# A change to a kernel

A Trainium2 kernel in Tile for eight cores. Each change is traced through the code before it is run; then its result is given, and at the end why.

## The inputs

From the reference program:

~~~python
kernel_name = 'mk_metaformer_d1_conv_nchw512_42a2f5'
~~~

The reference program's inputs, by name, type and shape, before any split over the cores:

~~~text
x: bfloat16 [16, 512, 32, 32]
L0_conv_w_qkv: bfloat16 [1536, 512]
L0_conv_w_proj: bfloat16 [512, 512]
L0_conv_b_proj: bfloat16 [512]
L0_ffn_fc1_w: bfloat16 [2048, 512]
L0_ffn_fc1_b: bfloat16 [2048]
L0_ffn_fc2_w: bfloat16 [256, 2048]
L0_ffn_fc2_b: bfloat16 [256]
~~~

## The kernel

This version passes the check below.

~~~python
from contextlib import ExitStack
import numpy as np
import concourse.bass as bass
from concourse import mybir
from concourse.libnrt import ArmIdentity, get_dma_mask_from_physical
from concourse.masks import make_identity
F32 = mybir.dt.float32
BF = mybir.dt.bfloat16
AF = mybir.ActivationFunctionType
OP = mybir.AluOpType
AX = mybir.AxisListType
ENG = mybir.EngineType
CORES = ("core_a", "core_b", "hbm")
C = 512
N = 1024
NCH = 2
CT = N // NCH
CF = CT // 2
def input_shard_spec():
    return {
        "x": (CORES, None, None, None),
        "L0_conv_w_proj": (CORES, None),
        "L0_ffn_fc1_w": (CORES, None),
        "L0_ffn_fc2_w": (None, CORES),
    }
def _interp_tables():
    pos = np.linspace(0.0, 1.0, C, dtype=np.float32) * np.float32(C // 2 - 1)
    i0 = np.clip(np.floor(pos).astype(np.int32), 0, C // 2 - 2)
    w = (pos - i0).astype(np.float32)
    wa = w.copy()
    wb = (1.0 - w).astype(np.float32)
    wa[0], wb[0] = 1.0, 0.0
    wa[C - 1], wb[C - 1] = 0.0, 1.0
    return np.broadcast_to(np.stack([wa, wb])[None], (128, 2, C)).copy()
def kernel(tc, ins, outs):
    nc = tc.nc
    out = outs[0].rearrange("b (p k) h w -> b p k (h w)", k=4)
    xin = ins["x"].rearrange("b (p k) h w -> b p k (h w)", k=4)
    groups = [list(range(8))]
    phys = {ArmIdentity(i, n=128).logical: ArmIdentity(i, n=128).pa for i in range(128)}
    tabs = nc.inline_tensor(_interp_tables(), name="interp_tab")
    stage = nc.dram_tensor("stage", [7 * NCH, 2, 128, 2 * CT], BF)
    with (
        tc.sbuf_pool(name="const", bufs=1) as cp,
        tc.sbuf_pool(name="big", bufs=1) as bp,
        tc.sbuf_pool(name="work", bufs=2) as wp,
        tc.psum_pool(name="pa", bufs=4) as pa,
        tc.psum_pool(name="pk", bufs=2) as pk,
    ):
        bstack = ExitStack()
        sp = bstack.enter_context(tc.sbuf_pool(name="startup", bufs=1))
        wn = sp.tile([128, 12, C], BF, name="wn")
        wq = ins["L0_conv_w_qkv"].rearrange("(t p) c -> p t c", p=128)
        xt = [bp.tile([128, 4, N], BF, name=f"xt{b}") for b in range(2)]
        nc.sync.dma_start(out=wn[:, 0:4], in_=wq[:, 0:4])
        nc.scalar.dma_start(out=xt[0][:, :, 0:512], in_=xin[0][:, :, 0:512])
        nc.sync.dma_start(out=wn[:, 8:12], in_=wq[:, 8:12])
        nc.scalar.dma_start(out=xt[0][:, :, 512:1024], in_=xin[0][:, :, 512:1024])
        f1n = sp.tile([128, 2, C], BF, name="f1n")
        nc.sync.dma_start(out=f1n[:], in_=ins["L0_ffn_fc1_w"].rearrange("(t p) c -> p t c", p=128))
        tab = sp.tile([128, 2, C], F32, name="tab")
        nc.sync.dma_start(out=tab[:], in_=tabs[:])
        nc.sync.dma_start(out=wn[:, 4:8], in_=wq[:, 4:8])
        f2n = sp.tile([128, 2, 256], BF, name="f2n")
        nc.sync.dma_start(out=f2n[:], in_=ins["L0_ffn_fc2_w"].rearrange("(p m) h -> p m h", m=2))
        pjn = sp.tile([64, C], BF, name="pjn")
        nc.sync.dma_start(out=pjn[:], in_=ins["L0_conv_w_proj"][:, :])
        bpj = cp.tile([128, 4], BF, name="bpj")
        nc.sync.dma_start(out=bpj[:], in_=ins["L0_conv_b_proj"].rearrange("(p k) -> p k", k=4))
        b1n = cp.tile([16, 128], BF, name="b1n")
        nc.sync.dma_start(out=b1n[:], in_=ins["L0_ffn_fc1_b"].rearrange("(m p) -> m p", p=128))
        b2n = cp.tile([128, 2], BF, name="b2n")
        nc.sync.dma_start(out=b2n[:], in_=ins["L0_ffn_fc2_b"].rearrange("(p m) -> p m", m=2))
        nc.sync.dma_start(out=xt[1][:], in_=xin[1])
        ident = cp.tile([128, 128], BF, name="ident")
        make_identity(nc, ident[:])
        ones = cp.tile([128, 128], BF, name="ones")
        nc.gpsimd.memset(ones[:], 1.0)
        ones32 = cp.tile([128, 128], F32, name="ones32")
        nc.gpsimd.memset(ones32[:], 1.0)
        scr = cp.tile([128, 2], F32, name="scr")
        mhalf = cp.tile([128, 8], F32, name="mhalf")
        nc.gpsimd.memset(mhalf[:], -0.5)
        bd = [cp.tile([128, 4, 128], BF, name=f"bd{b}") for b in range(2)]
        for b in range(2):
            nc.gpsimd.memset(bd[b][:], 0.0)
        wT = cp.tile([128, 4, 3 * C], BF, name="wT")
        rs = cp.tile([128, 12], F32, name="rs")
        def wsum(t, eng):
            if eng is nc.vector:
                rm = wp.tile([128, 1], F32, name="rm")
                nc.vector.tensor_reduce(rm[:], wn[:, t], AX.X, OP.add)
                nc.vector.tensor_scalar(rs[:, t:t + 1], rm[:], 1.0 / C, None, OP.mult)
            else:
                junk = sp.tile([128, C], BF, name="junk", bufs=2)
                nc.scalar.activation(junk[:], wn[:, t], AF.Copy, scale=1.0 / C, accum_out=rs[:, t:t + 1])
        def wsub(t):
            nc.vector.tensor_scalar(wn[:, t], wn[:, t], rs[:, t:t + 1], None, OP.subtract)
        def wtr(g):
            pt = pa.tile([128, 4, 2, 128], BF, name="a")
            for j in range(2):
                for k in range(4):
                    nc.tensor.transpose(pt[:, k, j], wn[:, 2 * g + j, k::4], ident[:])
            dst = wT[:, :, 256 * g:256 * g + 256]
            src = pt[:].rearrange("p k j d -> p k (j d)")
            if g in (0, 4):
                nc.vector.tensor_copy(dst, src)
            else:
                nc.scalar.copy(dst, src)
        mine = sp.tile([128, 1280], BF, name="mine")
        every = cp.tile([128, 8, 1280], BF, name="every")
        pm = cp.tile([128, 128], BF, name="pm")
        qid = cp.tile([128, 128], BF, name="qid")
        b1 = cp.tile([128, 16], F32, name="b1")
        b2 = cp.tile([128, 2], F32, name="b2")
        bp32 = cp.tile([128, 4], F32, name="bp32")
        def shared_prep():
            fA = sp.tile([128, 2, C + 2], F32, name="fA")
            fB = sp.tile([128, 2, C + 2], F32, name="fB")
            w1 = sp.tile([128, 2, 256], F32, name="w1")
            nc.gpsimd.memset(fA[:, :, 0:1], 0.0)
            nc.gpsimd.memset(fB[:, :, C:C + 1], 0.0)
            for t in range(2):
                nc.gpsimd.tensor_tensor(fA[:, t, 1:C + 1], f1n[:, t], tab[:, 0], OP.mult)
                nc.gpsimd.tensor_tensor(fB[:, t, 0:C], f1n[:, t], tab[:, 1], OP.mult)
            return fA, fB, w1
        def shared_adds(fA, fB, w1):
            nc.gpsimd.tensor_tensor(w1[:], fA[:, :, 0:C:2], fA[:, :, 1:C:2], OP.add)
            nc.gpsimd.tensor_tensor(w1[:], w1[:], fB[:, :, 1:C:2], OP.add)
            nc.gpsimd.tensor_tensor(w1[:], w1[:], fB[:, :, 2:C + 2:2], OP.add)
        def shared_prep2(fA, fB, w1):
            w1b = sp.tile([128, 2, 256], BF, name="w1b")
            f1s = sp.tile([128, 2], F32, name="f1s")
            nc.vector.tensor_reduce(f1s[:], w1[:], AX.X, OP.add)
            f1m = sp.tile([128, 2], F32, name="f1m")
            nc.vector.tensor_scalar(f1m[:], f1s[:], 1.0 / 256, None, OP.mult)
            for t in range(2):
                nc.vector.tensor_scalar(w1b[:, t], w1[:, t], f1m[:, t:t + 1], 0.5, OP.subtract, OP.mult)
            return w1b
        def shared_gather(w1b):
            pw = pa.tile([128, 1024], BF, name="a")
            for t in range(2):
                for j in range(2):
                    o = (t * 2 + j) * 128
                    nc.tensor.transpose(pw[:, o:o + 128], w1b[:, t, j::2], ident[:])
                    nc.tensor.transpose(pw[:, 512 + o:512 + o + 128], f2n[:, j, 128 * t:128 * t + 128], ident[:])
            nc.vector.tensor_copy(mine[:, 0:512], pw[:, 0:512])
            nc.vector.tensor_scalar(mine[:, 512:1024], pw[:, 512:1024], 0.5, None, OP.mult)
            pw2 = pa.tile([128, 4, 64], BF, name="a")
            for k in range(4):
                nc.tensor.transpose(pw2[:, k], pjn[:, 128 * k:128 * k + 128], ident[0:64, 0:64])
            nc.vector.tensor_copy(mine[:, 1024:1280], pw2[:].rearrange("p k o -> p (k o)"))
            with tc.collective(replica_groups=groups, shared_outs=[every[:]], sems=1) as cc:
                inc = cc.remote_dma_broadcast_einops(every[:], mine[:], remote_sem=cc.sems[0], repeat="R p f -> S p R f")
                cc.wait_inc(cc.sems[0], inc, acquire=[every[:]])
        def consts():
            pb = pa.tile([128, 16], BF, name="a")
            nc.tensor.transpose(pb[:], b1n[:], ident[0:16, 0:16])
            nc.vector.tensor_copy(b1[:], pb[:])
            nc.vector.tensor_scalar(b2[:], b2n[:], 0.5, None, OP.mult)
            nc.vector.tensor_copy(bp32[:], bpj[:])
            iv = ident[:].rearrange("p (f t) -> p f t", t=2)
            pv = pm[:].rearrange("p (f t) -> p f t", t=2)
            nc.vector.tensor_tensor(pv[:, :, 0:1], iv[:, :, 0:1], iv[:, :, 1:2], OP.subtract)
            nc.vector.tensor_tensor(pv[:, :, 1:2], iv[:, :, 1:2], iv[:, :, 0:1], OP.subtract)
            nc.vector.tensor_scalar(pm[:], pm[:], 0.5, None, OP.mult)
            nc.vector.tensor_scalar(qid[:], ident[:], -0.25, None, OP.mult)
        def w1T(h, j):
            o = ((h % 2) * 2 + j) * 128
            return every[:, h // 2, o:o + 128]
        def w2T(h, m):
            o = 512 + ((h % 2) * 2 + m) * 128
            return every[:, h // 2, o:o + 128]
        def pjT(pair):
            return every[:, :, 1024 + 64 * pair:1024 + 64 * pair + 64]
        def rsqrt_small(st, eps, tag):
            mv = wp.tile([128, 2, 4], F32, name=f"mv{tag}")
            nc.vector.tensor_scalar(mv[:], st[:], 1.0 / C, None, OP.mult)
            var = wp.tile([128, 4], F32, name=f"var{tag}")
            nc.vector.tensor_tensor(var[:], mv[:, 0], mv[:, 0], OP.mult)
            nc.vector.tensor_tensor(var[:], mv[:, 1], var[:], OP.subtract)
            nc.vector.tensor_scalar(var[:], var[:], 0.0, eps, OP.max, OP.add)
            r = wp.tile([128, 4], F32, name=f"r{tag}", bufs=4)
            nc.gpsimd.tensor_tensor(r[:], var[:], mhalf[:, 0:4], OP.pow)
            return r, mv
        r1 = {}
        xrt = {}
        sq1, rbs1, std = {}, {}, {}
        def SQ(b, i, ks_=(0, 2)):
            s = slice(512 * i, 512 * i + 512)
            if 0 in ks_:
                sq1[b, i] = wp.tile([128, 4, 512], BF, name="sq", bufs=2)
            sq = sq1[b, i]
            for k in ks_:
                if b == 0 and k == 2:
                    nc.vector.tensor_tensor(sq[:, 2:4], xt[b][:, 2:4, s], xt[b][:, 2:4, s], OP.mult)
                else:
                    nc.scalar.activation(sq[:, k:k + 2], xt[b][:, k:k + 2, s], AF.Square)
        def ST(b, i):
            sq = sq1[b, i]
            st = pa.tile([128, 2, 4], F32, name="a")
            for t in range(4):
                for k in range(4):
                    nc.tensor.matmul(st[:, 0, t:t + 1], lhsT=xt[b][:, k, 512 * i + 128 * t:512 * i + 128 * t + 128],
                                     rhs=ones[:, 0:1], start=k == 0, stop=k == 3)
            for t in range(4):
                for k in range(4):
                    nc.tensor.matmul(st[:, 1, t:t + 1], lhsT=sq[:, k, 128 * t:128 * t + 128],
                                     rhs=ones[:, 0:1], start=k == 0, stop=k == 3)
            std[b, i] = st
        def ST2(b, i):
            r1[b, i], _ = rsqrt_small(std[b, i], 1e-6, "a")
        def RBdg(b, i, eng):
            r = r1[b, i]
            dg = wp.tile([128, 4, 128], F32, name="dg", bufs=2)
            for t in range(4):
                eng.tensor_scalar(dg[:, t], ident[:], r[:, t:t + 1], None, OP.mult)
            rbs1[b, i] = dg
        def RB(b, i):
            dg = rbs1[b, i]
            pbt = pa.tile([128, 512], F32, name="a")
            nc.tensor.matmul(pbt[:], lhsT=ones32[:], rhs=dg[:].rearrange("p t n -> p (t n)"), start=True, stop=True)
            if i == 0:
                xrt[b] = bp.tile([128, 4, N], BF, name="xr")
            rbs = wp.tile([128, 512], F32, name="rbs")
            nc.scalar.copy(rbs[:], pbt[:])
            rbs1[b, i] = rbs
        def XR(b, i, k, eng):
            s = slice(512 * i, 512 * i + 512)
            eng.tensor_tensor(xrt[b][:, k, s], xt[b][:, k, s], rbs1[b, i][:], OP.mult)
        qe, vs, ke, ks, qsd, vtd, we = {}, {}, {}, {}, {}, {}, {}
        qpd, vpd, smd = {}, {}, {}
        def Tp(b, t):
            x = xt[b]
            if t == 0:
                qe[b] = bp.tile([128, 8, 512], BF, name="qe")
                vs[b] = bp.tile([128, 8, 512], BF, name="vs")
            xs = [x[:, k, 128 * t:128 * t + 128] for k in range(4)]
            qp = pa.tile([128, 8, 64], F32, name="a")
            for k in range(4):
                nc.tensor.matmul(qp[:].rearrange("p h c -> p (h c)"), lhsT=xs[k], rhs=wT[:, k, 0:512], start=k == 0, stop=k == 3)
            vp = pa.tile([128, 512], F32, name="a")
            for k in range(4):
                nc.tensor.matmul(vp[:], lhsT=xs[k], rhs=wT[:, k, 1024:1536], start=k == 0, stop=k == 3)
            qpd[b, t], vpd[b, t] = qp, vp
        def Td(b, t):
            qp = qpd[b, t]
            mx = wp.tile([128, 8], F32, name="mx")
            nc.vector.tensor_reduce(mx[:], qp[:], AX.X, OP.max)
            qs = wp.tile([128, 8, 64], F32, name="qs", bufs=5)
            nc.vector.tensor_tensor(qs[:], qp[:], mx[:].unsqueeze(2).to_broadcast([128, 8, 64]), OP.subtract)
            qsd[b, t] = qs
        def Ta(b, t):
            nc.scalar.activation(vs[b][:, t], vpd[b, t][:], AF.Copy, scale=r1[b, t // 4][:, t % 4:t % 4 + 1])
        def Ex(b, t):
            nc.scalar.activation(qe[b][:, t], qsd[b, t][:].rearrange("p h c -> p (h c)"), AF.Exp, scale=r1[b, t // 4][:, t % 4:t % 4 + 1])
        def Sm(b, t):
            sm = wp.tile([128, 8], F32, name="sm_")
            nc.vector.tensor_reduce(sm[:], qe[b][:, t].rearrange("p (h c) -> p h c", h=8), AX.X, OP.add)
            nc.vector.reciprocal(sm[:], sm[:])
            vh = vs[b][:, t].rearrange("p (h c) -> p h c", h=8)
            nc.gpsimd.tensor_tensor(vh, vh, sm[:].unsqueeze(2).to_broadcast([128, 8, 64]), OP.mult)
        def T(b, t, ex=True):
            Tp(b, t)
            if ex and t:
                Ex(b, t - 1)
            Td(b, t)
            Ta(b, t)
            if ex and t:
                Sm(b, t - 1)
        kpd = {}
        def Kp(b, m):
            if m == 0:
                ke[b] = bp.tile([128, 4, N], BF, name="ke")
                ks[b] = wp.tile([128, 4], F32, name="ks")
            kp = pk.tile([128, N], F32, name="k")
            for i in range(2):
                for k in range(4):
                    nc.tensor.matmul(kp[:, 512 * i:512 * i + 512], lhsT=wT[:, k, 512 + 128 * m:640 + 128 * m],
                                     rhs=xrt[b][:, k, 512 * i:512 * i + 512], start=k == 0, stop=k == 3)
            kpd[b, m] = kp
        def Kd(b, m):
            kp = kpd[b, m]
            km = wp.tile([128, 1], F32, name="km")
            nc.vector.tensor_reduce(km[:], kp[:], AX.X, OP.max, negate=True)
            nc.scalar.activation(ke[b][:, m], kp[:], AF.Exp, bias=km[:], accum_out=ks[b][:, m:m + 1])
        def K(b, m):
            Kp(b, m)
            Kd(b, m)
        def QV(b):
            qv = pa.tile([128, 4, 128], F32, name="a")
            for m in range(4):
                for t in range(8):
                    nc.tensor.matmul(qv[:, m], lhsT=qe[b][:, t, 128 * m:128 * m + 128], rhs=vs[b][:, t, 128 * m:128 * m + 128],
                                     start=t == 0, stop=t == 7)
            nc.vector.tensor_copy(bd[b][0:64, :, 0:64], qv[0:64, :, 0:64])
            nc.vector.tensor_copy(bd[b][64:128, :, 64:128], qv[64:128, :, 64:128])
        def WE(b):
            rk = wp.tile([128, 4], F32, name="rk")
            nc.vector.reciprocal(rk[:], ks[b][:])
            we[b] = wp.tile([128, 4, 4, 128], BF, name="we", bufs=1)
            for m in range(4):
                wep = pa.tile([128, 8, 64], F32, name="a")
                nc.tensor.matmul(wep[:], lhsT=bd[b][:, m], rhs=pjT(m), start=True, stop=True)
                src = wep[:].rearrange("d r o -> d (r o)").rearrange("d (p m) -> d m p", m=4)
                if m % 2:
                    nc.scalar.activation(we[b][:, m], src, AF.Copy, scale=rk[:, m:m + 1])
                else:
                    nc.vector.tensor_scalar(we[b][:, m], src, rk[:, m:m + 1], None, OP.mult)
        s2d, sqd, r2d, mrd, lld, based, ecd, rpd = {}, {}, {}, {}, {}, {}, {}, {}
        def Y(b, ch, half):
            n0 = ch * CT
            tt = xt[b][:, :, n0:n0 + CT]
            if half == 0:
                sqd[b, ch] = wp.tile([128, 4, CT], BF, name="sq", bufs=2)
                s2d[b, ch] = wp.tile([128, 2, CT], BF, name="s2")
            sq, s2 = sqd[b, ch], s2d[b, ch]
            for mt in (2 * half, 2 * half + 1):
                yp = pa.tile([128, CT], F32, name="a")
                for m in range(4):
                    nc.tensor.matmul(yp[:], lhsT=we[b][:, m, mt], rhs=ke[b][:, m, n0:n0 + CT], start=m == 0, stop=m == 3)
                nc.vector.scalar_tensor_tensor(tt[:, mt], yp[:], bp32[:, mt:mt + 1], tt[:, mt], OP.add, OP.add)
                if b == 0:
                    nc.scalar.activation(sq[:, mt], tt[:, mt], AF.Square)
                else:
                    nc.vector.tensor_tensor(sq[:, mt], tt[:, mt], tt[:, mt], OP.mult)
            nc.vector.tensor_tensor(s2[:, half], tt[:, 2 * half], tt[:, 2 * half + 1], OP.add)
        def S(b, ch):
            s2, sq = s2d[b, ch], sqd[b, ch]
            st = pa.tile([128, 2, 4], F32, name="a")
            for t in range(4):
                for k in range(2):
                    nc.tensor.matmul(st[:, 0, t:t + 1], lhsT=s2[:, k, 128 * t:128 * t + 128], rhs=ones[:, 0:1], start=k == 0, stop=k == 1)
            for t in range(4):
                for k in range(4):
                    nc.tensor.matmul(st[:, 1, t:t + 1], lhsT=sq[:, k, 128 * t:128 * t + 128], rhs=ones[:, 0:1], start=k == 0, stop=k == 3)
            r2d[b, ch] = rsqrt_small(st, 1e-5, "b")
        def gelu_table():
            nc.scalar.activation(scr[:, 0:1], mhalf[:, 0:1], AF.Gelu)
        def exp_table():
            nc.scalar.activation(scr[:, 1:2], mhalf[:, 0:1], AF.Exp)
        def S2(b, ch):
            r2, mv2 = r2d[b, ch]
            mr = wp.tile([128, 4], F32, name="mr")
            nc.vector.tensor_tensor(mr[:], mv2[:, 0], r2[:], OP.mult)
            dr = wp.tile([128, 4, 128], BF, name="dr", bufs=2)
            dm = wp.tile([128, 4, 128], BF, name="dm", bufs=2)
            for t in range(4):
                nc.vector.tensor_scalar(dr[:, t], ident[:], r2[:, t:t + 1], None, OP.mult)
            for t in range(4):
                nc.vector.tensor_scalar(dm[:, t], pm[:], mr[:, t:t + 1], None, OP.mult)
            r2d[b, ch] = (dr, dm)
        def B(b, ch):
            n0 = ch * CT
            tt = xt[b][:, :, n0:n0 + CT]
            dr, dm = r2d[b, ch]
            s2 = s2d[b, ch]
            bt = pk.tile([128, 2, CT], F32, name="k")
            rp, mp = bt[:, 0], bt[:, 1]
            nc.tensor.matmul(rp, lhsT=ones[:], rhs=dr[:].rearrange("p t n -> p (t n)"), start=True, stop=True)
            nc.tensor.matmul(mp, lhsT=ones[:], rhs=dm[:].rearrange("p t n -> p (t n)"), start=True, stop=True)
            for j in range(2):
                nc.vector.tensor_tensor(s2[:, j], s2[:, j], rp, OP.mult)
            ll = wp.tile([128, 2, CF], BF, name="ll")
            nc.vector.tensor_tensor(ll[:], s2[:, :, 0::2], s2[:, :, 1::2], OP.add)
            lld[b, ch], rpd[b, ch] = ll, (rp, mp)
        def Bm(b, ch):
            tt = xt[b][:, :, ch * CT:ch * CT + CT]
            rp, mp = rpd[b, ch]
            r1b = wp.tile([128, CT], BF, name="r1b")
            nc.scalar.activation(r1b[:], rp, AF.Copy, bias=1.0)
            md = wp.tile([128, CT], BF, name="md")
            nc.scalar.copy(md[:], mp)
            base = wp.tile([128, 2, 4, CF], BF, name="base")
            for k in range(4):
                nc.gpsimd.tensor_tensor(base[:, :, k], tt[:, k].rearrange("p (s n) -> p s n", s=2), r1b[:].rearrange("p (s n) -> p s n", s=2), OP.mult)
            mrd[b, ch], based[b, ch] = md, base
        htd, fod = {}, {}
        HF = CF // 2
        def cols(sub):
            return slice(0, CF) if sub is None else slice(HF * sub, HF * sub + HF)
        def fc2(b, ch, h, sub, ms=(0, 1)):
            for m in ms:
                nc.tensor.matmul(fod[b, ch][:, m, cols(sub)], lhsT=w2T(h, m), rhs=htd[b, ch][:, h, cols(sub)], start=False, stop=h == 15)
        LAG = 2
        def F(b, ch, hs=range(16), sub=None):
            ll, cs_ = lld[b, ch], cols(sub)
            n = cs_.stop - cs_.start
            for h in hs:
                if h == 0:
                    if not sub:
                        htd[b, ch] = wp.tile([128, 16, CF], BF, name="ht", bufs=1)
                        fod[b, ch] = pk.tile([128, 2, 512], F32, name="k")
                    for m in range(2):
                        nc.tensor.matmul(fod[b, ch][:, m, cs_], lhsT=qid[:], rhs=ll[:, m, cs_], start=True, stop=False)
                hp = pa.tile([128, n], F32, name="a")
                for j in range(2):
                    nc.tensor.matmul(hp[:], lhsT=w1T(h, j), rhs=ll[:, j, cs_], start=j == 0, stop=j == 1)
                nc.scalar.activation(htd[b, ch][:, h, cs_], hp[:], AF.Gelu, bias=b1[:, h:h + 1])
                if h >= LAG:
                    fc2(b, ch, h - LAG, sub)
            if h == 15:
                for h in range(16 - LAG, 16):
                    fc2(b, ch, h, sub)
        ed = {}
        def Ra(b, ch, sub=None):
            if not sub:
                ed[b, ch] = wp.tile([128, 2, 2, CF], BF, name="e", bufs=1)
            e = ed[b, ch]
            for s in range(2) if sub is None else (sub,):
                for j in range(2):
                    nc.scalar.activation(e[:, s, j].rearrange("p (f t) -> p f t", t=2),
                                         fod[b, ch][:, j, cols(s)].unsqueeze(2).to_broadcast([128, HF, 2]), AF.Identity, bias=b2[:, j:j + 1])
        def Rd(b, ch, sub=None):
            e, md, base = ed[b, ch], mrd[b, ch], based[b, ch]
            for s in range(2) if sub is None else (sub,):
                mds = md[:, CF * s:CF * s + CF].unsqueeze(1).to_broadcast([128, 2, CF])
                nc.vector.tensor_tensor(e[:, s], e[:, s], mds, OP.subtract)
                bs = base[:, s].rearrange("p (j k) n -> p j k n", j=2)
                for j in range(2):
                    nc.vector.tensor_tensor(bs[:, j], bs[:, j], e[:, s, j].unsqueeze(1).to_broadcast([128, 2, CF]), OP.add)
        def D(b, ch, s):
            n0 = ch * CT + s * CF
            res = based[b, ch]
            q = (b * NCH + ch) * 2 + s
            for arm in tc.SwitchCoreId([ENG.Pool, ENG.SP], n=128):
                rank = arm.logical % 8
                dst = phys[arm.logical - rank]
                def mask(k):
                    return get_dma_mask_from_physical(phys[arm.logical - rank + k].phys, dst.phys)
                def land(k):
                    return stage[(k - 1) * NCH + ch][s] if b == 0 else stg[:, ch, s, k - 1]
                if rank:
                    cs.remote_dma(land(rank), res[:, s].rearrange("p k n -> p (k n)"), remote_sem=cs.sems[q],
                                  pid=dst.pnc, routing_id=dst.rid, dma_engine_mask=mask(rank))
                else:
                    nc.sync.dma_start(out=out[b, :, :, n0:n0 + CF], in_=res[:, s])
                    if q == 0:
                        cs.wait_entry_barrier(synchronizes=[stage[:], stg[:]])
                    cs.wait_inc(cs.sems[q], sum(bin(mask(k)).count("1") for k in range(1, 8)), acquire=[land(k) for k in range(1, 8)])
                    for k in range(1, 8):
                        nc.sync.dma_start(out=out[2 * k + b, :, :, n0:n0 + CF], in_=land(k).rearrange("p (k n) -> p k n", k=4))
        v, g, A = nc.vector, nc.gpsimd, nc.scalar
        with tc.manual_schedule(engines={ENG.PE, ENG.Activation, ENG.DVE, ENG.Pool}):
            wsum(0, A)
            wsum(2, v)
            wsum(1, A)
            wsum(3, A)
            wsub(0)
            wsub(1)
            wsub(2)
            wsub(3)
            SQ(0, 0)
            wtr(0)
            wsum(9, A)
            wtr(1)
            ST(0, 0)
            wsum(11, A)
            wsum(8, v)
            wsub(8)
            wsum(10, v)
            wsub(9)
            wsub(10)
            wsub(11)
            ST2(0, 0)
            wtr(4)
            wtr(5)
            SQ(0, 1)
            T(0, 0)
            RBdg(0, 0, v)
            ST(0, 1)
            fw = shared_prep()
            wsum(4, A)
            T(0, 1)
            ST2(0, 1)
            wsum(5, A)
            T(0, 2)
            shared_adds(*fw)
            RB(0, 0)
            wsub(4)
            wsub(5)
            wsum(6, A)
            T(0, 3)
            wtr(2)
            wsum(7, A)
            RBdg(0, 1, v)
            XR(0, 0, 0, v)
            XR(0, 0, 1, v)
            XR(0, 0, 2, g)
            XR(0, 0, 3, g)
            T(0, 4)
            wsub(6)
            wsub(7)
            RB(0, 1)
            SQ(1, 0, (0,))
            w1b = shared_prep2(*fw)
            T(0, 5)
            wtr(3)
            XR(0, 1, 0, v)
            XR(0, 1, 1, v)
            XR(0, 1, 2, g)
            XR(0, 1, 3, g)
            SQ(1, 0, (2,))
            shared_gather(w1b)
            bstack.close()
            stg = bstack.enter_context(tc.sbuf_pool(name="stgp", bufs=1)).tile([128, NCH, 2, 7, 2 * CT], BF, name="stg")
            T(0, 6)
            SQ(1, 1, (0,))
            K(0, 0)
            T(0, 7)
            SQ(1, 1, (2,))
            ST(1, 0)
            Ex(0, 7)
            K(0, 1)
            ST2(1, 0)
            Sm(0, 7)
            ST(1, 1)
            K(0, 2)
            ST2(1, 1)
            consts()
            K(0, 3)
            RBdg(1, 0, g)
            QV(0)
            T(1, 0)
            WE(0)
            RBdg(1, 1, g)
            Y(0, 0, 0)
            RB(1, 0)
            T(1, 1)
            Y(0, 0, 1)
            RB(1, 1)
            S(0, 0)
            T(1, 2)
            S2(0, 0)
            Y(0, 1, 0)
            B(0, 0)
            Ex(1, 2)
            Y(0, 1, 1)
            Bm(0, 0)
            gelu_table()
            Sm(1, 2)
            S(0, 1)
            with tc.collective(replica_groups=groups, shared_outs=[stage[:], stg[:]], sems=4 * NCH) as cs:
                F(0, 0, hs=range(0, 3))
                T(1, 3, ex=False)
                S2(0, 1)
                F(0, 0, hs=range(3, 5))
                B(0, 1)
                F(0, 0, hs=range(5, 7))
                T(1, 4, ex=False)
                Bm(0, 1)
                F(0, 0, hs=range(7, 10))
                T(1, 5, ex=False)
                for k in range(4):
                    XR(1, 0, k, g)
                F(0, 0, hs=range(10, 13))
                T(1, 6, ex=False)
                for k in range(4):
                    XR(1, 1, k, g)
                F(0, 0, hs=range(13, 16))
                Ra(0, 0)
                exp_table()
                T(1, 7, ex=False)
                Rd(0, 0)
                D(0, 0, 0)
                D(0, 0, 1)
                Ex(1, 3)
                K(1, 0)
                Sm(1, 3)
                Ex(1, 4)
                K(1, 1)
                Sm(1, 4)
                Ex(1, 5)
                Ex(1, 6)
                K(1, 2)
                Sm(1, 5)
                Ex(1, 7)
                Sm(1, 6)
                Sm(1, 7)
                K(1, 3)
                gelu_table()
                F(0, 1, hs=range(0, 3))
                QV(1)
                WE(1)
                F(0, 1, hs=range(3, 4))
                Y(1, 0, 0)
                Y(1, 0, 1)
                F(0, 1, hs=range(4, 7))
                S(1, 0)
                F(0, 1, hs=range(7, 11))
                S2(1, 0)
                F(0, 1, hs=range(11, 14))
                B(1, 0)
                F(0, 1, hs=range(14, 16))
                Ra(0, 1)
                Bm(1, 0)
                F(1, 0, hs=range(0, 6), sub=0)
                Rd(0, 1)
                D(0, 1, 0)
                D(0, 1, 1)
                Y(1, 1, 0)
                F(1, 0, hs=range(6, 11), sub=0)
                Y(1, 1, 1)
                F(1, 0, hs=range(11, 16), sub=0)
                S(1, 1)
                Ra(1, 0, 0)
                F(1, 0, hs=range(0, 4), sub=1)
                Rd(1, 0, 0)
                D(1, 0, 0)
                F(1, 0, hs=range(4, 7), sub=1)
                S2(1, 1)
                F(1, 0, hs=range(7, 12), sub=1)
                B(1, 1)
                F(1, 0, hs=range(12, 16), sub=1)
                Ra(1, 0, 1)
                Bm(1, 1)
                F(1, 1, hs=range(0, 4), sub=0)
                Rd(1, 0, 1)
                D(1, 0, 1)
                F(1, 1, hs=range(4, 16), sub=0)
                Ra(1, 1, 0)
                F(1, 1, hs=range(0, 4), sub=1)
                Rd(1, 1, 0)
                D(1, 1, 0)
                F(1, 1, hs=range(4, 16), sub=1)
                Ra(1, 1, 1)
                Rd(1, 1, 1)
                D(1, 1, 1)
        bstack.close()
~~~

## The check

Each version is built for the chip and then run in the instruction-level simulator with its race detector on. The run must end, and the outputs must be finite and agree with the reference within bounds. A version can fail by a data race, a semaphore race, a deadlock, NaN or inf, wrong values, a read of memory that it has not written, or a refusal by the build. The simulator fills memory that was never written with NaN and refuses most reads of bytes that still belong to an earlier tile. Tile gives a tile its slot at its first write; tiles of one tag take their slots in the order in which the code first writes them, while other ready work may be reordered; a deadlock over slots is found when the kernel is built. The race detector takes semaphore waits and drains, with what follows from them, as order. Queue order serves between TensorE's matmuls and transposes, except in the row-tile case below; on another engine it does not order a compute instruction's write after an earlier compute instruction's read, whatever the distance. It also counts as data races, when nothing orders them, two engines on one PSUM bank and 32-partition quadrant, reads included; two matmuls from different row tiles of one tiling mode into one bank and quadrant; and two Pool instructions in which different Q7 cores both read or both write the same 16 partitions, the cores being counted from each operand's start partition. A wait on an engine's compute instruction covers its earlier compute instructions. Most reads of SBUF or PSUM bytes last written under another tensor's name are refused, padding included.

## Change 1, to the kernel above

~~~diff
--- before.py
+++ after.py
@@ -308,23 +308,24 @@
                 else:
                     nc.vector.tensor_scalar(we[b][:, m], src, rk[:, m:m + 1], None, OP.mult)
         s2d, sqd, r2d, mrd, lld, based, ecd, rpd = {}, {}, {}, {}, {}, {}, {}, {}
-        def Y(b, ch, half):
+        def Y(b, ch, mts):
             n0 = ch * CT
             tt = xt[b][:, :, n0:n0 + CT]
-            if half == 0:
+            if 0 in mts:
                 sqd[b, ch] = wp.tile([128, 4, CT], BF, name="sq", bufs=2)
                 s2d[b, ch] = wp.tile([128, 2, CT], BF, name="s2")
             sq, s2 = sqd[b, ch], s2d[b, ch]
-            for mt in (2 * half, 2 * half + 1):
+            for mt in mts:
                 yp = pa.tile([128, CT], F32, name="a")
                 for m in range(4):
                     nc.tensor.matmul(yp[:], lhsT=we[b][:, m, mt], rhs=ke[b][:, m, n0:n0 + CT], start=m == 0, stop=m == 3)
                 nc.vector.scalar_tensor_tensor(tt[:, mt], yp[:], bp32[:, mt:mt + 1], tt[:, mt], OP.add, OP.add)
-                if b == 0:
+                if b == 0 or (ch == 0 and mt % 2 == 0):
                     nc.scalar.activation(sq[:, mt], tt[:, mt], AF.Square)
                 else:
                     nc.vector.tensor_tensor(sq[:, mt], tt[:, mt], tt[:, mt], OP.mult)
-            nc.vector.tensor_tensor(s2[:, half], tt[:, 2 * half], tt[:, 2 * half + 1], OP.add)
+                if mt % 2:
+                    nc.vector.tensor_tensor(s2[:, mt // 2], tt[:, mt - 1], tt[:, mt], OP.add)
         def S(b, ch):
             s2, sq = s2d[b, ch], sqd[b, ch]
             st = pa.tile([128, 2, 4], F32, name="a")
@@ -364,61 +365,76 @@
             ll = wp.tile([128, 2, CF], BF, name="ll")
             nc.vector.tensor_tensor(ll[:], s2[:, :, 0::2], s2[:, :, 1::2], OP.add)
             lld[b, ch], rpd[b, ch] = ll, (rp, mp)
-        def Bm(b, ch):
-            tt = xt[b][:, :, ch * CT:ch * CT + CT]
+        r1d = {}
+        def Bc(b, ch, dve=False):
             rp, mp = rpd[b, ch]
             r1b = wp.tile([128, CT], BF, name="r1b")
-            nc.scalar.activation(r1b[:], rp, AF.Copy, bias=1.0)
             md = wp.tile([128, CT], BF, name="md")
-            nc.scalar.copy(md[:], mp)
+            if dve:
+                nc.vector.tensor_scalar(r1b[:], rp, 1.0, None, OP.add)
+                nc.vector.tensor_copy(md[:], mp)
+            else:
+                nc.scalar.activation(r1b[:], rp, AF.Copy, bias=1.0)
+                nc.scalar.copy(md[:], mp)
+            r1d[b, ch], mrd[b, ch] = r1b, md
+        def Bb(b, ch):
+            tt = xt[b][:, :, ch * CT:ch * CT + CT]
             base = wp.tile([128, 2, 4, CF], BF, name="base")
+            r1v = r1d[b, ch][:].rearrange("p (s n) -> p s n", s=2)
             for k in range(4):
-                nc.gpsimd.tensor_tensor(base[:, :, k], tt[:, k].rearrange("p (s n) -> p s n", s=2), r1b[:].rearrange("p (s n) -> p s n", s=2), OP.mult)
-            mrd[b, ch], based[b, ch] = md, base
+                nc.gpsimd.tensor_tensor(base[:, :, k], tt[:, k].rearrange("p (s n) -> p s n", s=2), r1v, OP.mult)
+            based[b, ch] = base
         htd, fod = {}, {}
         HF = CF // 2
+        HTB = 2
         def cols(sub):
             return slice(0, CF) if sub is None else slice(HF * sub, HF * sub + HF)
-        def fc2(b, ch, h, sub, ms=(0, 1)):
-            for m in ms:
-                nc.tensor.matmul(fod[b, ch][:, m, cols(sub)], lhsT=w2T(h, m), rhs=htd[b, ch][:, h, cols(sub)], start=False, stop=h == 15)
-        LAG = 2
+        LAG = 3
+        pend = []
+        def fc2():
+            b, ch, h, sub, cs_ = pend.pop(0)
+            fo, o = fod[b, ch]
+            fs = slice(o + cs_.start, o + cs_.stop)
+            for m in range(2):
+                if h == 0:
+                    nc.tensor.matmul(fo[:, m, fs], lhsT=qid[:], rhs=lld[b, ch][:, m, cs_], start=True, stop=False)
+                nc.tensor.matmul(fo[:, m, fs], lhsT=w2T(h, m), rhs=htd[b, ch][:, h, cs_], start=False, stop=h == 15)
         def F(b, ch, hs=range(16), sub=None):
-            ll, cs_ = lld[b, ch], cols(sub)
-            n = cs_.stop - cs_.start
+            cs_ = cols(sub)
+            ll = lld[b, ch]
             for h in hs:
-                if h == 0:
-                    if not sub:
-                        htd[b, ch] = wp.tile([128, 16, CF], BF, name="ht", bufs=1)
-                        fod[b, ch] = pk.tile([128, 2, 512], F32, name="k")
-                    for m in range(2):
-                        nc.tensor.matmul(fod[b, ch][:, m, cs_], lhsT=qid[:], rhs=ll[:, m, cs_], start=True, stop=False)
-                hp = pa.tile([128, n], F32, name="a")
+                if h == 0 and not sub:
+                    htd[b, ch] = wp.tile([128, 16, CF], BF, name="ht", bufs=HTB)
+                    if b and ch:
+                        fod[b, ch] = fod[b, 0][0], 256
+                    else:
+                        fod[b, ch] = pk.tile([128, 2, 512], F32, name="k"), 0
+                hp = pa.tile([128, cs_.stop - cs_.start], F32, name="a")
                 for j in range(2):
                     nc.tensor.matmul(hp[:], lhsT=w1T(h, j), rhs=ll[:, j, cs_], start=j == 0, stop=j == 1)
                 nc.scalar.activation(htd[b, ch][:, h, cs_], hp[:], AF.Gelu, bias=b1[:, h:h + 1])
-                if h >= LAG:
-                    fc2(b, ch, h - LAG, sub)
-            if h == 15:
-                for h in range(16 - LAG, 16):
-                    fc2(b, ch, h, sub)
+                pend.append((b, ch, h, sub, cs_))
+                if len(pend) > LAG:
+                    fc2()
+        def flush():
+            while pend:
+                fc2()
+        def R(b, ch, sub=None):
+            md, base = mrd[b, ch], based[b, ch]
+            fo, o = fod[b, ch]
+            e = wp.tile([128, 2, 2, CF], BF, name="e", bufs=1) if not sub else ed[b, ch]
+            ed[b, ch] = e
+            ss = range(2) if sub is None else (sub,)
+            for s in ss:
+                for j in range(2):
+                    nc.vector.scalar_tensor_tensor(
+                        e[:, s, j].rearrange("p (f t) -> p f t", t=2),
+                        fo[:, j, o + HF * s:o + HF * s + HF].unsqueeze(2).to_broadcast([128, HF, 2]), b2[:, j:j + 1],
+                        md[:, CF * s:CF * s + CF].rearrange("p (f t) -> p f t", t=2), OP.add, OP.subtract)
+            for s in ss:
+                bs = base[:, s].rearrange("p (j k) n -> p j k n", j=2)
+                nc.vector.tensor_tensor(bs, bs, e[:, s].unsqueeze(2).to_broadcast([128, 2, 2, CF]), OP.add)
         ed = {}
-        def Ra(b, ch, sub=None):
-            if not sub:
-                ed[b, ch] = wp.tile([128, 2, 2, CF], BF, name="e", bufs=1)
-            e = ed[b, ch]
-            for s in range(2) if sub is None else (sub,):
-                for j in range(2):
-                    nc.scalar.activation(e[:, s, j].rearrange("p (f t) -> p f t", t=2),
-                                         fod[b, ch][:, j, cols(s)].unsqueeze(2).to_broadcast([128, HF, 2]), AF.Identity, bias=b2[:, j:j + 1])
-        def Rd(b, ch, sub=None):
-            e, md, base = ed[b, ch], mrd[b, ch], based[b, ch]
-            for s in range(2) if sub is None else (sub,):
-                mds = md[:, CF * s:CF * s + CF].unsqueeze(1).to_broadcast([128, 2, CF])
-                nc.vector.tensor_tensor(e[:, s], e[:, s], mds, OP.subtract)
-                bs = base[:, s].rearrange("p (j k) n -> p j k n", j=2)
-                for j in range(2):
-                    nc.vector.tensor_tensor(bs[:, j], bs[:, j], e[:, s, j].unsqueeze(1).to_broadcast([128, 2, CF]), OP.add)
         def D(b, ch, s):
             n0 = ch * CT + s * CF
             res = based[b, ch]
@@ -524,106 +540,117 @@
             T(1, 0)
             WE(0)
             RBdg(1, 1, g)
-            Y(0, 0, 0)
+            Y(0, 0, (0, 1))
             RB(1, 0)
             T(1, 1)
-            Y(0, 0, 1)
+            Y(0, 0, (2, 3))
             RB(1, 1)
+            T(1, 2)
             S(0, 0)
-            T(1, 2)
+            for k in range(4):
+                XR(1, 0, k, g)
+            T(1, 3)
             S2(0, 0)
-            Y(0, 1, 0)
+            Tp(1, 4)
+            Ex(1, 3)
             B(0, 0)
-            Ex(1, 2)
-            Y(0, 1, 1)
-            Bm(0, 0)
+            Td(1, 4)
+            Ta(1, 4)
+            Sm(1, 3)
+            Bc(0, 0)
+            Tp(1, 5)
+            Ex(1, 4)
             gelu_table()
-            Sm(1, 2)
-            S(0, 1)
+            Td(1, 5)
+            Ta(1, 5)
+            Sm(1, 4)
+            Bb(0, 0)
             with tc.collective(replica_groups=groups, shared_outs=[stage[:], stg[:]], sems=4 * NCH) as cs:
                 F(0, 0, hs=range(0, 3))
-                T(1, 3, ex=False)
-                S2(0, 1)
-                F(0, 0, hs=range(3, 5))
-                B(0, 1)
-                F(0, 0, hs=range(5, 7))
-                T(1, 4, ex=False)
-                Bm(0, 1)
-                F(0, 0, hs=range(7, 10))
-                T(1, 5, ex=False)
-                for k in range(4):
-                    XR(1, 0, k, g)
-                F(0, 0, hs=range(10, 13))
                 T(1, 6, ex=False)
+                F(0, 0, hs=range(3, 6))
                 for k in range(4):
                     XR(1, 1, k, g)
-                F(0, 0, hs=range(13, 16))
-                Ra(0, 0)
+                Y(0, 1, (0, 1))
+                F(0, 0, hs=range(6, 8))
+                T(1, 7, ex=False)
+                F(0, 0, hs=range(8, 10))
+                Y(0, 1, (2, 3))
+                F(0, 0, hs=range(10, 12))
+                S(0, 1)
+                F(0, 0, hs=range(12, 14))
+                S2(0, 1)
+                F(0, 0, hs=range(14, 16))
                 exp_table()
-                T(1, 7, ex=False)
-                Rd(0, 0)
+                Kp(1, 0)
+                Ex(1, 5)
+                Ex(1, 6)
+                Ex(1, 7)
+                flush()
+                R(0, 0)
+                B(0, 1)
+                Bc(0, 1)
                 D(0, 0, 0)
                 D(0, 0, 1)
-                Ex(1, 3)
-                K(1, 0)
-                Sm(1, 3)
-                Ex(1, 4)
-                K(1, 1)
-                Sm(1, 4)
-                Ex(1, 5)
-                Ex(1, 6)
-                K(1, 2)
+                Kd(1, 0)
                 Sm(1, 5)
-                Ex(1, 7)
+                Kp(1, 1)
+                Kd(1, 1)
                 Sm(1, 6)
+                Kp(1, 2)
+                Kd(1, 2)
                 Sm(1, 7)
-                K(1, 3)
+                Kp(1, 3)
+                Kd(1, 3)
+                Bb(0, 1)
                 gelu_table()
-                F(0, 1, hs=range(0, 3))
                 QV(1)
+                F(0, 1, hs=range(0, 2))
                 WE(1)
-                F(0, 1, hs=range(3, 4))
-                Y(1, 0, 0)
-                Y(1, 0, 1)
-                F(0, 1, hs=range(4, 7))
+                F(0, 1, hs=range(2, 4))
+                Y(1, 0, (0, 1))
+                F(0, 1, hs=range(4, 6))
+                Y(1, 0, (2, 3))
+                F(0, 1, hs=range(6, 8))
                 S(1, 0)
-                F(0, 1, hs=range(7, 11))
+                F(0, 1, hs=range(8, 12))
                 S2(1, 0)
-                F(0, 1, hs=range(11, 14))
+                F(0, 1, hs=range(12, 14))
                 B(1, 0)
                 F(0, 1, hs=range(14, 16))
-                Ra(0, 1)
-                Bm(1, 0)
-                F(1, 0, hs=range(0, 6), sub=0)
-                Rd(0, 1)
+                Bc(1, 0)
+                Y(1, 1, (0,))
+                flush()
+                R(0, 1)
                 D(0, 1, 0)
                 D(0, 1, 1)
-                Y(1, 1, 0)
+                Bb(1, 0)
+                Y(1, 1, (1,))
+                F(1, 0, hs=range(0, 6), sub=0)
+                Y(1, 1, (2,))
                 F(1, 0, hs=range(6, 11), sub=0)
-                Y(1, 1, 1)
+                Y(1, 1, (3,))
                 F(1, 0, hs=range(11, 16), sub=0)
                 S(1, 1)
-                Ra(1, 0, 0)
                 F(1, 0, hs=range(0, 4), sub=1)
-                Rd(1, 0, 0)
+                R(1, 0, 0)
                 D(1, 0, 0)
                 F(1, 0, hs=range(4, 7), sub=1)
                 S2(1, 1)
                 F(1, 0, hs=range(7, 12), sub=1)
                 B(1, 1)
                 F(1, 0, hs=range(12, 16), sub=1)
-                Ra(1, 0, 1)
-                Bm(1, 1)
+                Bc(1, 1, dve=True)
                 F(1, 1, hs=range(0, 4), sub=0)
-                Rd(1, 0, 1)
+                R(1, 0, 1)
                 D(1, 0, 1)
+                Bb(1, 1)
                 F(1, 1, hs=range(4, 16), sub=0)
-                Ra(1, 1, 0)
                 F(1, 1, hs=range(0, 4), sub=1)
-                Rd(1, 1, 0)
+                R(1, 1, 0)
                 D(1, 1, 0)
                 F(1, 1, hs=range(4, 16), sub=1)
-                Ra(1, 1, 1)
-                Rd(1, 1, 1)
+                flush()
+                R(1, 1, 1)
                 D(1, 1, 1)
         bstack.close()
~~~

### Trace

1. The hunks, in order.
- `Y` takes a tuple `mts`. It touches tags "sq", "s2", "a", moves some squares to ScalarE, and emits the `s2` add after each odd `mt`.
- `Bm` splits into `Bc` (tags "r1b", "md", an optional VectorE form) and `Bb` (tag "base", Pool).
- `fc2` becomes a FIFO `pend` with `LAG = 3`. "ht" goes from `bufs=1` to `HTB = 2`. `fod[1,1]` shares the tile of `fod[1,0]` at column 256.
- `Ra` and `Rd` merge into `R` on VectorE (tag "e").
- The schedule moves T(1,3) to T(1,7), XR(1,·), Y(0,1,·), B(0,1), K(1,·) and Bb.

2. `Y`: does every `s2` half get its two inputs? With (0, 1), `mt=1` adds tt[0] and tt[1] into s2[0]. With (2, 3), `mt=3` fills s2[1]. The split calls (0,), (1,), (2,), (3,) do the same, and `if 0 in mts` allocates once. S(1,1) follows Y(1,1,(3,)). All four `sq[:, mt]` are written before S, by ScalarE or VectorE. The values are unchanged.

3. Y(0,1) now runs later. It reads `ke[0]` and `we[0]`. `ke[1]` (one buffer) is first written by Kd(1,0), and `we[1]` by WE(1); both come after Y(0,1,(2,3)).

4. FIFO by hand, F(0,0). h=0,1,2 only push. At h=3 the length is 4, so h=0 pops: the `qid` matmul with `start=True`, then `w2T(0,m)`, for m=0 in one bank and m=1 in the other. A middle trip, h=8, pops h=5. After h=15, entries 13, 14 and 15 remain and `flush()` empties them before R(0,0). F(0,1) likewise flushes before R(0,1).

5. F(1,0): does R(1,0,0) read finished sums? After sub 0, entries 13 to 15 remain. F(1,0, 0..3, sub=1) makes four pops: 13, 14, 15 of sub 0 and h=0 of sub 1. So columns 0:128 are complete. The same count covers R(1,0,1) after four steps of (1,1) sub 0, and R(1,1,0). The last flush covers R(1,1,1).

6. Shared banks: (1,0) fills columns 0:256 and (1,1) fills 256:512 of the same two banks. A `start=True` clears the bits of the whole bank, as the Trainium skill's PSUM page states, so an open group would lose its sum. The FIFO pops h=15 of one group before h=0 of the next, so no group is open at a clear; the data stay. VectorE reads of the tile against TensorE writes are one tensor in one bank, where Tile orders the pair.

7. Tag "k", two slots. bt(0,0) is freed by Bc(0,0). fod(0,0) lives until R(0,0). Kp(1,0) takes the slot of bt(0,0). B(0,1) takes the slot of fod(0,0), and its matmuls come after the flush on TensorE while R(0,0) precedes B(0,1) on VectorE. Kp(1,1) takes the slot of bt(0,1), whose readers in B(0,1) and Bc(0,1) come before Kd(1,0). Later fod(0,1) and bt(1,0) are live, then fod(1,0) with bt(1,1). Never three at once, so no cycle.

8. Tag "qs", five slots: Td(1,5), Td(1,6), Td(1,7) wait for Ex after `exp_table()`, three live. "md", "r1b", "ll", "dr", "s2" each reuse a slot whose last reader (R, Bb, F, B) is earlier in the code. "base" of (1,0) needs D(0,0,·) done; D depends on nothing later in Bb(1,0). "rbs" and "xr" for image 1 are read after RB(1,·) and after K(0,3).

9. New operands. `scalar_tensor_tensor` in R has one PSUM input (`fo`), an fp32 pointer scalar in SBUF and a bf16 `md`, all from partition 0: (fo + b2) − md is what Ra and Rd computed. The broadcast add has three free dims (2, 2, 256), and the three-pattern layout carries 3-D patterns with partitions counted separately, so it fits. The `Bc` VectorE form reads PSUM with one input and writes SBUF.

10. Space: "ht" is 16 × 256 × 2 = 8192 B per slot, so a second slot adds 8192 B. Does it fit? Sum per partition, with 32 B padding.
- const: wT 12288, every 20480, bd 2048, ones32 512, five tiles of 256 (ident, ones, pm, qid, b1n) 1280, small 320: 36928.
- big: xt 16384, xr, qe, vs, ke 8192 each: 49152.
- work: sq 8192, dg 4096, rbs 4096, qs 10240, we 4096, s2 4096, dr 2048, dm 2048, ll 2048, r1b 2048, md 2048, base 8192, ht 16384, e 2048, together 71680; small tags 960: 72640.

11. The three total 158720. The startup pool is about 36480 B and closes before `stg` opens, so the larger second phase counts: `stg` is 2 × 2 × 7 × 1024 × 2 = 57344 B. Sum 216064 B = 211 KiB.

12. The Trainium skill's SBUF page gives 224 KiB active less 16 KiB of descriptor scratch, about 208 KiB = 212992 B. The sum is 3072 B above it. With one "ht" slot it was 207872 B, 203 KiB, which agrees with the passing version. Could another removed tile pay for it? The diff drops no tag: "e" keeps 2048, "r1b", "md" and "base" keep their sizes. Nothing closes the excess.

13. Weighing: data flow, PSUM groups, slots and operands close. What stays is space: with `HTB = 2` the pools const, big, work and `stg` are open together and need 211 KiB where about 208 KiB is usable. The margin is small and the limit is given as approximate, which leaves some doubt. The forecast is that the build will refuse the kernel for lack of SBUF, before any instruction runs.

Verdict before the run: the build refuses it (chance of passing: 24 in 100).

### Result

The version was refused by the build.

~~~text
ValueError: Not enough space for pool "stgp" with 56 kb per partition, max_allocated=0 in MemoryType.SB. There was 52.84375 kb per partition left
Pool allocated at kernel.py:606
~~~

## Trying a fix

Steps 10 to 12 found it: "stgp" needs 56 kb, 52.84375 kb are left, so 3232 B are missing after `HTB = 2`. The new schedule holds three "qs" tiles, not five; two surplus slots give back 4096 B and keep the second "ht" slot.

~~~diff
--- before.py
+++ after.py
@@ -248,5 +248,5 @@
             mx = wp.tile([128, 8], F32, name="mx")
             nc.vector.tensor_reduce(mx[:], qp[:], AX.X, OP.max)
-            qs = wp.tile([128, 8, 64], F32, name="qs", bufs=5)
+            qs = wp.tile([128, 8, 64], F32, name="qs", bufs=3)
             nc.vector.tensor_tensor(qs[:], qp[:], mx[:].unsqueeze(2).to_broadcast([128, 8, 64]), OP.subtract)
             qsd[b, t] = qs
~~~

The space left becomes 54112 + 4096 = 58208 B against 57344 B for `stg`, 864 B to spare. Before `Td(1, 7)` the code has `Ex(1, 4)`, so only the tiles of tokens 5, 6 and 7 are live and no slot waits for a later `Ex`. The remaining risk is a fault never reached before, such as the new broadcast add in `R` or the reads of shared banks. A pass is likely. Chance of passing: 80 in 100.

The patched version passed the check.

The run confirms that two "qs" slots bring the pools within the partition, and that three slots suffice for the new schedule in the check; the patched version was not run on a chip. The patch cures the fault and keeps `HTB = 2`. It gives up two slots by which `Td` could run further ahead of `Ex`. The broadcast add in `R` and the shared banks passed with it; no run tested those hunks alone.

## Why change 1 failed

The deciding rule, that pools open together must fit the usable bytes of a partition, comes from the message; the approximate limit is on the Trainium skill's SBUF page. Before the change, `bufs=1` on "ht" left room for `stg`: with 8192 B fewer in "work", about 60.84 KiB would have been left when `stg` asked for its pool.

On a chip. The build refuses this version, so no program exists and nothing reaches a chip.

The trace in hindsight. The forecast was right, and for the real cause. Steps 10 to 12 decided it, and they hold. By the trace's sum 54272 B (53 KiB) would remain before `stg`; the message leaves 54112 B. The 160 B between them has no printed source; the limit itself was stated as approximate. The result settles the doubt in step 13 about that limit. Step 8's "three live" for "qs" agrees with the patched version, which passes with three slots.

To carry over. When a change adds a slot or enlarges a tile, add up in bytes all pools open together with its pool, in each phase in which the set of open pools differs, against the usable SBUF per partition.
